# A change to a kernel

A Trainium2 kernel in raw Bass. Each change is traced through the code before it is run; then its result is given, and at the end why.

## The inputs

From the reference program:

~~~python
kernel_name = 'mk_gnn_preln_d2_gnn_r8_59b4fa'
~~~

The reference program's inputs, by name, type and shape:

~~~text
x: float32 [6250, 128]
src: int32 [106250]
dst: int32 [106250]
edge_type_16: int32 [106250]
L0_gnn_W1: float32 [128, 128]
L0_gnn_b1: float32 [128]
L0_gnn_W2: float32 [128, 128]
L0_gnn_b2: float32 [128]
L1_gnn_edge_emb_W: float32 [16, 32]
L1_gnn_msg_W: float32 [128, 160]
L1_gnn_msg_b: float32 [128]
L1_gnn_upd_W: float32 [128, 128]
L1_gnn_upd_b: float32 [128]
L1_gnn_ln_g: float32 [128]
L1_gnn_ln_b: float32 [128]
~~~

## The kernel

This version passes the check below. Parts that the changes do not touch are left out, as marked.

~~~python
import concourse.bass as bass
from concourse import mybir
from contextlib import ExitStack
from collections import namedtuple
P = 128
C = 8
GE = C * P
GROUPS_STEP = 4
STEPS_MAIN = 13
BLOCK_C = GROUPS_STEP * C
GROUPS = 2 * STEPS_MAIN * GROUPS_STEP
Early = namedtuple("Early", "start v blocks groups first")
def gnn_program(nc, N, x, src, dst, first_dst, etype_cols, etype, W1T, b1, W2T, b2, embT, msgWT, msg_b,
# ... lines 14 to 18 left out
    i32 = mybir.dt.int32
    u8 = mybir.dt.uint8
# ... lines 21 to 23 left out
    F = x.shape[1]
    TILES = x.shape[0] // P
    SPILL = 3
    BUCKETS = TILES + SPILL
# ... lines 28 to 34 stand in the diff
    EXTRA = SORTED - B
    FIRST = tuple(n * GROUPS_STEP for n in NB)
    NG = tuple(GROUPS - f for f in FIRST)
# ... lines 38 to 40 left out
    WIN_G, WIN_B = P, 2 * P
    WINDOWS = TILES + 1
    COLS = WINDOWS * P + P
    UNITS = []
    while sum(map(len, UNITS)) < BUCKETS:
        at = sum(map(len, UNITS))
        UNITS.append(range(at, at + (7 if len(UNITS) < 4 else 6)))
    U, J = len(UNITS), 7
# ... lines 49 to 51 left out
    HALVES = ((0, 4), (4, 3))
    STEP = 7
    DIGIT = 16
    HIGHS = WIN_B // DIGIT + 2
    COUNTS = [[]] + [[range(b * GROUPS_STEP, (b + 1) * GROUPS_STEP)] for b in range(NB[0] - 1)]
# ... lines 57 to 59 left out
    COUNTS_BEFORE = [sum(map(len, COUNTS[:b])) for b in range(NB[0] + 1)]
    assert max(map(len, COUNTS)) <= GROUPS_STEP and COLS % DIGIT == 0 and N // DIGIT + HIGHS <= COLS // DIGIT
    STEPS = TILES // STEP
# ... lines 63 to 69 stand in the diff
        PAIR_UNITS.append(range(at, at + (4 if len(PAIR_UNITS) < 4 else 3)))
    PAIR = 2 * U
    PAIRED = NB[1] // 2 * PAIR
    assert PAIR_UNITS[-1][0] == TILES and PAIR_UNITS[-1][-1] - SPILL + 1 >= PAIR_UNITS[-1][0]
    assert len(PAIR_UNITS) == PAIR and sum(map(len, PAIR_UNITS)) == BUCKETS
    NEAR_HALVES = ((0, 4), (4, 3))
    ctx = ExitStack()
    with ctx:
# ... lines 78 to 81 left out
        def placed(name, shape, dt, within, at):
            return nc.alloc_sbuf_tensor_at(name, shape, dt, offset=begins[within] + at)
        def sem(name):
# ... lines 85 to 91 stand in the diff
        h2_tab = nc.dram_tensor("h2_tab", (P, TILES, F), fp32, kind="Internal").ap()
        near_tab = nc.dram_tensor("near_tab", (NB[0], P, BUCKETS, WIN_B), u8, kind="Internal").ap()
# ... lines 94 to 101 left out
        far = sb("far", [P, GROUPS * C])
# ... lines 103 to 106 left out
        first_tile = sb("first_tile", [P, GROUPS], i32)
# ... lines 108 to 117 left out
        far_w = sb("far_w", [P, C])
        fb_idx_cols = sb("fb_idx_cols", [P, C], i32)
        columns_b = sb("columns_b", [P, P], bf16)
# ... lines 121 to 145 left out
        rows_all = sb("rows_all", [P, 2 * C * K3 * F], bf16)
        rows = [rows_all[:, s * C * K3 * F:(s + 1) * C * K3 * F].rearrange("p (c f) -> p c f", f=K3 * F) for s in range(2)]
        rows_f = [rows_all[:, 2 * s * GE:2 * (s + 1) * GE].bitcast(fp32).rearrange("p (c f) -> p c f", f=F) for s in range(2)]
        hot = [sb(f"hot{s}", [P, C, P]) for s in range(2)]
        hot_b = [h[:, :, :].rearrange("p c f -> p (c f)").bitcast(bf16)[:, 0:GE].rearrange("p (c f) -> p c f", f=P)
                 for h in hot]
        src_in_all = sb("src_in_all", [P, 2 * J * P], bf16)
        src_in = [src_in_all[:, s * J * P:(s + 1) * J * P] for s in range(2)]
        src_hot = [sb(f"src_hot{s}", [P, J * P], bf16) for s in range(2)]
        NEAR_IN = 2 * len(PAIR_UNITS[0]) * WIN_B
# ... lines 156 to 163 stand in the diff
        htab = sb("htab", [P, TILES, K3 * F], bf16)
        region_a = sb("region_a", [P, 6300])
        htab2 = placed("htab2", [P, TILES, 2, F], fp32r, "htab", 0)
        BEYOND = TILES * 8 * F - (begins["region_a"] - begins["htab"])
# ... lines 168 to 185 left out
        def carver(region):
            at = [0]
            def take(shape, dt=fp32, size=4):
# ... lines 189 to 206 stand in the diff
        assert BEYOND + RING * NEAR_IN <= 4 * 6300 and 8 * GE + 16 * WIN_B <= 4 * C * K3 * F
        assert begins["dst_all"] + 16 * (WIDES - 1) * WIN_B <= begins["first_tile"]
# ... lines 209 to 211 left out
        message_rest = [placed("message_rest0", [P, J, F], fp32r, "region_a", 2 * WIDE + 2 * MESSAGES),
                        placed("message_rest1", [P, J, F], fp32r, "rows_all", 8 * GE)]
        dst_slots = [placed(f"dst_slots{k}", [P, J, WIN_B], bf16, "dst_all", k * WIDE // 2) for k in range(2)]
        hot_narrow = placed("hot_narrow", [P, C, P], bf16, "rank1", 0)
        spilled = [placed("spilled0", [P, SPILL, 2, F], fp32r, "rel", 0),
# ... lines 217 to 241 stand in the diff
        region_b = sb("region_b", [P, 6528])
        take = carver(region_b)
        BC, T = BLOCK_C, TILES
# ... lines 245 to 253 left out
        take = carver(region_b)
        h_u = [take([P, n, F]) for _ in range(STEPS) for _, n in HALVES]
        take = carver(region_b)
# ... lines 257 to 263 left out
        take = carver(region_b)
# ... lines 265 to 269 left out
        all_w = limits[:, 0, 0:C]
        banks = ctx.enter_context(nc.psum_tensor("banks", [P, 8, 512], fp32))
        sum_ps = [banks[:, 0, 2 * s * P:(2 * s + 1) * P] for s in range(2)]
        count_ps = banks[:, 0, P:P + 1]
        bsum_ps = [[banks[:, k, 0:WIN_B] for k in own] for own in ((1, 3), (1, 4), (1, 1))]
# ... lines 275 to 277 left out
        digits_ps = [banks[0:DIGIT, 2, k * HIGHS:(k + 1) * HIGHS] for k in range(GROUPS_STEP)]
# ... lines 279 to 287 left out
        degree_ps = banks[:, 2, 128:128 + T]
# ... lines 289 to 300 left out
        consts = sem("consts")
        cleared = sem("cleared")
# ... lines 303 to 321 left out
        unit_summed = sem("unit_summed")
# ... lines 323 to 329 left out
        near_widened = sem("near_widened")
# ... lines 331 to 339 left out
        digit_hot_ready = sem("digit_hot_ready")
        digits_done = sem("digits_done")
        digits_ready = sem("digits_ready")
        counted = sem("counted")
# ... lines 344 to 357 left out
        fb_hot = sem("fb_hot")
# ... lines 359 to 382 left out
        h2_stored = sems("h2_stored", 2)
        h2_loaded = sems("h2_loaded", 3)
# ... lines 385 to 389 left out
# ... lines 390 to 397 stand in the diff
# ... lines 398 to 425 left out
            def done(self, ins):
                ins.then_inc(dve_step, 1)
                self.n += 1
            def wait(self):
                self.eng.wait_ge(dve_step, self.base + self.n)
# ... lines 431 to 447 left out
        def tiles(i, h):
            t0, n = HALVES[h]
            return bass.ds(i * STEP + t0, n)
        part = lambda k: slice(k * F, (k + 1) * F)
# ... lines 452 to 535 left out
        LAST = tuple(n * U for n in NB)
# ... lines 537 to 558 left out
        def _(sp):
# ... lines 560 to 579 left out
            def load_types(to, g, done):
# ... lines 581 to 588 stand in the diff
                    sp.wait_ge(rows_scaled, v + 1)
                    sp.dma_start(tab_v[1][:, in_unit(v), :], h_u[v]).then_inc(stored[h], 16)
# ... lines 591 to 761 left out
        def _(pool):
# ... lines 763 to 771 left out
            nc.gpsimd.memset(ones_b[:, :], 1.0).then_inc(consts, 1)
            nc.gpsimd.memset(eps[:, :], EPS).then_inc(consts, 1)
# ... lines 774 to 786 stand in the diff
                                    base=0, pattern=[[1, P]], channel_multiplier=-1).then_inc(consts, 1)
# ... lines 788 to 791 left out
            def clear_sums(layer):
# ... lines 793 to 800 left out
                nc.gpsimd.memset(agg[:, TILES * P:], 0.0).then_inc(sums_cleared, 1)
# ... lines 802 to 804 left out
            def table_complete(layer):
                if layer == 2:
# ... lines 807 to 814 stand in the diff
                        out=to[:, c, :], out_offset=None, in_=tab[layer],
                        in_offset=bass.IndirectOffsetOnAxis(ap=cols[:, c:c + 1], axis=0)).then_inc(done, 16)
            for k, values in enumerate((LOW, HIGH)):
# ... lines 818 to 831 stand in the diff
            def last_sum(i):
                pool.wait_ge(z_scaled, i + 1)
# ... lines 834 to 840 stand in the diff
# ... lines 841 to 871 left out
        def _(act):
            def normalise(i, h, to, func, inp, k):
                t0, n = HALVES[h]
                for j in range(n):
                    t = bass.ds(i * STEP + (t0 + j), 1)
                    last = nc.scalar.activation(to[h][:, j:j + 1, :], inp(j, t), func,
                                                bias=nmr[k][:, t], scale=rstd[k][:, t])
                return last
# ... lines 880 to 883 left out
# ... lines 884 to 890 stand in the diff
# ... lines 891 to 911 left out
            def source_rows(i):
# ... lines 913 to 919 stand in the diff
# ... lines 920 to 1021 left out
            nc.scalar.activation(agg[:, :], ones[:, 0:1].broadcast_to([P, COLS]), ACT.Copy, scale=0.0).then_inc(sums_cleared, 1)
# ... lines 1023 to 1026 left out
            for i in range(STEPS):
                if i == 2:
# ... lines 1029 to 1045 stand in the diff
                    nc.scalar.activation(near[slot][:, at:at + own, :], near_ps[h][:, 0:own, :], ACT.Copy)\
                        .then_inc(near_made, 1)
# ... lines 1048 to 1054 stand in the diff
                for h in range(2):
                    piece = 2 * n + h
                    if piece >= WIDES:
                        before, half = divmod(piece - WIDES, 2)
                        if half == 0:
                            act.wait_ge(half_summed, before + 1)
# ... lines 1061 to 1115 left out
        def _(pe):
            def mm(to, left, right, start=True, stop=True):
                return nc.tensor.matmul(to, left, right, start=start, stop=stop)
# ... lines 1119 to 1130 stand in the diff
                    mm(count_ps, hot_b[s][:, c, :], ones_b[:, 0:1], c == 0, c == C - 1)
# ... lines 1132 to 1163 left out
            def row_tile(first, t):
                return t if t < TILES else bass.ds(first + (t - TILES), 1)
            def near_build(n, h):
# ... lines 1167 to 1171 left out
                    pe.wait_ge(near_made, 2 * n + h - 1)
# ... lines 1173 to 1196 stand in the diff
                t, slots = UNITS[u][j], slice(j * P, (j + 1) * P)
# ... lines 1198 to 1245 left out
            for layer in range(LAYERS):
# ... lines 1247 to 1253 left out
                def summed_unit(n):
# ... lines 1255 to 1261 left out
                    pe.wait_ge(message_rests, n + 1)
# ... lines 1263 to 1274 stand in the diff
                        pe.wait_ge(block_added, OFF[1] + 2 * (pair - 1))
# ... lines 1276 to 1290 left out
                    for h in range(2):
# ... lines 1292 to 1294 left out
                        for j in range(size):
# ... lines 1296 to 1299 left out
                            else:
# ... lines 1301 to 1317 stand in the diff
                        kt = group_at(2, b * U + u + 1) if layer == 2 else None
# ... lines 1319 to 1327 left out
                        if layer == 0 and u == 3:
# ... lines 1329 to 1331 left out
                                sort_before(b + 3)
# ... lines 1333 to 1338 stand in the diff
                        this = Group(layer, k)
                        pe.wait_ge(hot_ready[this.ring], this.done)
                        if this.n > 0:
                            pe.wait_ge(group_added, this.n)
# ... lines 1343 to 1346 left out
                        else:
                            pe.wait_ge(gathered[this.ring], 16 * C * this.done)
                        last = window_sum(layer, this.slot)
                        if layer == 2 and unit_at(k) is not None:
                            i, half = unit_at(k)
                            if EARLY[2][i].blocks:
                                pe.wait_ge(block_added, OFF[2] + EARLY[2][i].blocks)
# ... lines 1354 to 1365 stand in the diff
                        pe.wait_ge(far_ready, 1)
                        mm(flag_ps, far_one[:, 0:1], ones[:, 0:1]).then_inc(setup_done, 1)
                if layer == 2:
                    pe.wait_ge(type_rows_ready, 1)
# ... lines 1370 to 1376 stand in the diff
# ... lines 1377 to 1441 left out
        def _(dve):
# ... lines 1443 to 1454 left out
            def mean_and_var(k):
# ... lines 1456 to 1464 left out
                steps.wait()
                V.scalar_tensor_tensor(out=var[:, own], in0=var[:, own], scalar=1.0 / F, in1=std[:, own],
                                       op0=ALU.mult, op1=ALU.add).then_inc(stats_ready, 1)
            def make_norm(k):
                own = ROW_PARTS[k]
                dve.wait_ge(std_ready, k + 1)
# ... lines 1471 to 1482 stand in the diff
# ... lines 1483 to 1536 left out
            def of_pairs(to, numbers, pairs, op):
                n, size = to.shape[1], to.shape[2]
                return V.tensor_tensor(twos(to), twos(numbers), pairs.unsqueeze(2).broadcast_to([P, n, size // 2, 2]), op)
# ... lines 1540 to 1547 left out
            def sort_same(b, piece):
                cols = slice(b * BC, (b + 1) * BC)
                if piece == 0:
                    steps.done(of_pairs(same, every(tile_flat[:, cols], BC), tile_no[:, cols, :], ALU.is_equal))
                    return
                steps.wait()
                steps.done(V.tensor_tensor(same, same, up_to, ALU.mult))
            def sort_own():
                steps.wait()
                steps.done(V.tensor_tensor(earlier, tile_by_col, before_row.unsqueeze(1).broadcast_to([P, BC, TP]), ALU.mult))
                steps.done(V.tensor_tensor(same[:, :, 0:16], same[:, :, 0:16], same[:, :, 16:32], ALU.add))
# ... lines 1559 to 1564 left out
            def make_digits(k):
                if k == 0:
# ... lines 1567 to 1577 left out
                    steps.done(V.tensor_single_scalar(dst_low.rearrange("p g c -> p (g c)"), dst_all[:, :], DIGIT - 1,
# ... lines 1579 to 1607 stand in the diff
                pair = lambda a: a.unsqueeze(2).broadcast_to([P, BC, 2])
# ... lines 1609 to 1704 left out
            for i in range(STEPS + 1):
# ... lines 1706 to 1712 stand in the diff
                    sort_own()
# ... lines 1714 to 1722 left out
# ... lines 1723 to 1730 stand in the diff
# ... lines 1731 to 1982 left out
            for layer in range(LAYERS):
# ... lines 1984 to 2005 left out
                def block_add(b, groups):
                    blocks = OFF[layer] + b
                    dve.wait_ge(unit_summed, (OFF[1] + added_with(b) if layer == 1 else blocks + 1) * U)
                    ps = pair_ps[b // 2 % 2][:, b % 2, :] if layer == 1 else bsum_ps[layer][b % 2]
                    spill = spill_ps[b // 2 % 2][:, b % 2, :] if layer == 1 and b * U < PAIRED else None
                    window_add(b * GROUPS_STEP, WIN_B, ps, groups, blocks, block_added, spill)
                def groups_before(at):
                    return GOFF[layer] + sum(place <= at - behind for place in PLACES[layer])
                behind = 2 if layer == 0 else 1
                cleared_at = 1 + layer * (2 * STEPS + 1)
                def main(b, first):
# ... lines 2017 to 2044 left out
                    def group_hot(k):
                        this = Group(layer, k)
                        g = this.g
# ... lines 2048 to 2058 stand in the diff
                        else:
                            made.then_inc(hot_ready[this.ring], 1)
                    def group_rows(k):
                        this = Group(layer, k)
                        dve.wait_ge(gathered[this.ring], 16 * C * this.done)
# ... lines 2064 to 2073 stand in the diff
                                make_digit_hot(b)
# ... lines 2075 to 2086 left out
                        elif u == 5:
                            if b + 1 < SORTED:
# ... lines 2089 to 2103 stand in the diff
                            far_edges(u - 3)
                    def copy_spills(pair):
                        if pair == 0:
                            dve.wait_ge(edges_in, EDGE_LOADS + 32)
                        else:
                            dve.wait_ge(unit_summed, OFF[1] * U + pair * PAIR)
# ... lines 2110 to 2168 left out
                    if layer == 2 and b == NB[2] - 1:
                        message_rests_of(LAST[2] - 1)
                owns = []
                unrolled(NB[layer], main)
                for at in range(LAST[layer] - behind, LAST[layer]):
                    if group_at(layer, at) is not None:
                        group_add(group_at(layer, at), OFF[layer] + NB[layer] - 1)
                block_add(NB[layer] - 1, groups_before(LAST[layer]))
# ... lines 2177 to 2186 left out
                with dve.If(far_n > 0):
# ... lines 2188 to 2194 left out
                    def fb_group(g, first):
# ... lines 2196 to 2200 left out
                        if layer == 2:
                            dve.wait_ge(fb_types_done, g + 1)
                            V.tensor_tensor(rows_f[0], type_ps, rows_f[0], ALU.add).then_inc(fb_pre, 1)
                        if layer == 0:
                            V.tensor_copy(all_w, dst_all[:, bass.ds(g * C, C)])
                        V.tensor_copy(far_w[:, :], far[:, bass.ds(g * C, C)]).then_inc(fb_added, 1)
                        def fb_window(w, first):
# ... lines 2208 to 2215 stand in the diff
                            V.tensor_single_scalar(far_w[:, :], far_w[:, :], float(-P), op=ALU.add).then_inc(fb_added, 1)
# ... lines 2217 to 2219 left out
                            if layer == 0:
                                V.tensor_tensor(deg[:, bass.ds(w, 1)], deg[:, bass.ds(w, 1)], count_ps, ALU.add).then_inc(fb_added, 1)
# ... lines 2222 to 2281 left out
    N, F = a["x"].shape
    E = a["src"].shape[0]
    assert (GROUPS - 1) * GE < E <= GROUPS * GE
    rows = -(-N // P) * P
# ... lines 2286 to 2314 left out
~~~

## The check

Each version is built for the chip and then run in the instruction-level simulator with its race detector on. The run must end, and the outputs must be finite and agree with the reference within bounds. A version can fail by a data race, a semaphore race, a deadlock, NaN or inf, wrong values, a read of memory that it has not written, or a refusal by the build. The simulator fills memory that was never written with NaN and refuses most reads of bytes that still belong to an earlier tile.

## Change 1, to the kernel above

~~~diff
--- before.py
+++ after.py
@@ -28,7 +28,7 @@
     ETD, TYPES = embT.shape
     LAYERS = 3
     B = STEPS_MAIN
-    NB = (B + 6, B + 6, B + 2)
+    NB = (B + 5, B + 5, B + 2)
     STORED = NB[2]
     OFF = (0, NB[0], NB[0] + NB[1])
     SORTED = max(NB)
@@ -63,7 +63,7 @@
     EPS = 1e-5
     K3 = 3
     PAIRS_FROM = min(FIRST) * C
-    NEAR_SLOTS, RING, WIDES = 3, 6, 3
+    NEAR_SLOTS, ROW_SLOTS, RING, WIDES = 2, 3, 6, 3
     PAIR_UNITS = []
     while sum(map(len, PAIR_UNITS)) < BUCKETS:
         at = sum(map(len, PAIR_UNITS))
@@ -85,7 +85,7 @@
             return ctx.enter_context(nc.semaphore(name))
         def sems(name, n):
             return [sem(f"{name}{k}") for k in range(n)]
-        tab = [nc.dram_tensor(f"table{k}", (TILES * P, F if k > 0 else K3 * F), fp32 if k > 0 else bf16,
+        tab = [nc.dram_tensor(f"table{k}", (TILES * P, F), fp32,
                               kind="Internal").ap() for k in range(LAYERS)]
         tab_v = [t.rearrange("(t p) f -> p t f", p=P) for t in tab]
         parts_tab = nc.dram_tensor("parts_tab", (P, TILES, K3 * F), bf16, kind="Internal").ap()
@@ -156,8 +156,8 @@
         type_f = placed("type_f", [P, K3, F], fp32, "src_in_all", 4 * WIN_B * 4)
         type_p = placed("type_p", [P, K3, F], bf16, "src_in_all", 16 * WIN_B + 4 * K3 * F)
         assert 16 * WIN_B + 6 * K3 * F <= 8 * J * P and 8 * F <= 16 * WIN_B
-        hot_end = hot[0][:, C // 2:C, :].rearrange("p c f -> p (c f)").bitcast(bf16)
-        from_hot = [h[:, :].rearrange("p (j f) -> p j f", f=P) for h in (*src_hot, hot_end[:, 0:J * P])]
+        from_hot_end = placed("from_hot_end", [P, J * P], bf16, "rows_all", 8 * GE)
+        from_hot = [h[:, :].rearrange("p (j f) -> p j f", f=P) for h in (*src_hot, from_hot_end)]
         agg = sb("agg", [P, COLS])
         x_or_cnt = sb("x_or_cnt", [P, COLS])
         xres = x_or_cnt[:, 0:TILES * F].rearrange("p (t f) -> p t f", f=F)
@@ -189,18 +189,35 @@
                 a, at[0] = carve(region, at[0], shape, dt, size)
                 return a
             return take
+        NEAR, BC = 4 * J * WIN_B, BLOCK_C
+        dst_hot = [placed(f"dst_hot{k}", [P, J, WIN_B], bf16, "x_or_cnt", k * NEAR // 2) for k in range(2)]
+        dst_hot.append(src_in_all[:, :].rearrange("p (j f) -> p j f", f=WIN_B))
+        near = [placed("near0", [P, J, WIN_B], fp32r, "x_or_cnt", NEAR), placed("near1", [P, J, WIN_B], fp32r, "region_a", BEYOND)]
+        near_bytes = [placed("near_bytes0", [P, J * WIN_B], u8, "x_or_cnt", 2 * NEAR),
+                      placed("near_bytes1", [P, J * WIN_B], u8, "region_a", BEYOND + NEAR)]
         take = carver(region_a)
-        dst_hot = [take([P, J, WIN_B], bf16, 2) for _ in range(2)]
-        dst_hot.append(src_in_all[:, :].rearrange("p (j f) -> p j f", f=WIN_B))
-        near = [take([P, J, WIN_B], bf16, 2) for _ in range(NEAR_SLOTS)]
-        BC = BLOCK_C
+        take([P, (BEYOND + NEAR + NEAR // 4) // 4])
         code_i = take([P, 3 * BUCKETS], i32)
         code_f = take([P, 2, BUCKETS])
         code_T = take([BUCKETS, 2 * P], bf16, 2)
         sort_small = take([P, 4, BC])
         split_codes = [take([P, 2 * BC, 2], fp16, 2) for _ in range(2)]
         slot_pairs = take([P, BC, 2], fp16, 2)
-        take_low = placed("take_low", [DIGIT, DIGIT // 2, P], fp32, "region_a", (4 * 6300 - 4 * DIGIT // 2 * P) // 32 * 32)
+        take_low = take([DIGIT, 2 * P - DIGIT])
+        spilled_first = placed("spilled_first", [P, SPILL, 2, F], fp32r, "x_or_cnt", 2 * NEAR + NEAR // 4)
+        COUNT_SPACE = 2 * NEAR + NEAR // 4 + 4 * GROUPS * C
+        count2 = placed("count2", [DIGIT, COLS // DIGIT], fp32, "x_or_cnt", COUNT_SPACE)
+        digit_hot = placed("digit_hot", [P, 2 * GROUPS_STEP * 2 * C, HIGHS], bf16, "x_or_cnt", COUNT_SPACE + 1664)
+        dst_high = placed("dst_high", [P, GROUPS, C], i32, "x_or_cnt", 2 * NEAR + NEAR // 4)
+        dst_low = placed("dst_low", [P, GROUPS, C], i32, "x_or_cnt", COUNT_SPACE + 1664)
+        far_block = placed("far_block", [P, EXTRA * BLOCK_C], fp32, "x_or_cnt", COUNT_SPACE + 1664)
+        assert COUNT_SPACE + 1664 + 8 * GROUPS_STEP * C * HIGHS <= 4 * COLS and 4 * COLS // DIGIT <= 1664
+        assert 8 * SPILL * F <= 4 * GROUPS * C <= 8 * GROUPS_STEP * C * HIGHS
+        digits = placed("digits", [P, GROUPS, 2, C], bf16, "far", 0)
+        base_high = placed("base_high", [P, GROUPS], i32, "rows_all", 8 * GE + 2 * J * P)
+        block_high = placed("block_high", [P, GROUPS], i32, "rows_all", 8 * GE + 2 * J * P + 448)
+        digit_pairs = placed("digit_pairs", [P, 2 * GROUPS_STEP * 2 * C, 2], bf16, "rows_all", 8 * GE + 2 * J * P + 896)
+        assert 8 * GE + 2 * J * P + 896 + 16 * GROUPS_STEP * C <= 2 * 2 * C * K3 * F and 4 * GROUPS <= 448
         near_in = [placed(f"near_in{k}", [P, NEAR_IN], u8, "region_a", BEYOND + k * NEAR_IN) for k in range(RING)]
         near_wide = [placed(f"near_wide{k}", [P, 4, WIN_B], fp32r, "dst_all", 16 * k * WIN_B) for k in range(WIDES - 1)]
         near_wide.append(placed(f"near_wide{WIDES - 1}", [P, 4, WIN_B], fp32r, "rows_all", 8 * GE))
@@ -217,25 +234,15 @@
                    placed("spilled1", [P, SPILL - 1, 2, F], fp32r, "rank1", 0),
                    placed("spilled2", [P, 1, 2, F], fp32r, "src_in_all", 0)]
         assert 8 * SPILL * F <= 4 * GROUPS * C and 8 * (SPILL - 1) * F <= 4 * BLOCK_COLS
-        count2 = placed("count2", [DIGIT, COLS // DIGIT], fp32, "x_or_cnt", 0)
-        digits = placed("digits", [P, GROUPS, 2, C, 2], bf16, "x_or_cnt", 2048)
-        dst_high = placed("dst_high", [P, GROUPS, C], i32, "x_or_cnt", 2048 + 64 * GROUPS)
-        dst_low = placed("dst_low", [P, GROUPS, C], i32, "x_or_cnt", 2048 + 96 * GROUPS)
-        base_high = placed("base_high", [P, GROUPS], i32, "x_or_cnt", 2048 + 128 * GROUPS)
-        block_high = placed("block_high", [P, GROUPS], i32, "x_or_cnt", 2048 + 132 * GROUPS)
-        digit_hot = placed("digit_hot", [P, 2 * GROUPS_STEP * 2 * C, HIGHS], bf16, "x_or_cnt", 2048 + 136 * GROUPS)
-        near_bytes = [placed(f"near_bytes{k}", [P, J * WIN_B], u8, "x_or_cnt", 2048 + 136 * GROUPS + 5120 + k * J * WIN_B)
-                      for k in range(2)]
-        far_block = placed("far_block", [P, EXTRA * BLOCK_C], fp32, "x_or_cnt", 2048 + 64 * GROUPS)
         types_wide = placed("types_wide", [GROUPS, GE], i32, "x_or_cnt", 0)
         types_row = placed("types_row", [GROUPS, GE], bf16, "rank1", 0)
         assert 2 * GE <= 4 * BLOCK_COLS
         assert 2 * WIDE + 3 * MESSAGES <= 4 * 6300 and 8 * GE + MESSAGES <= 4 * C * K3 * F
         assert WIDE <= 4 * (GROUPS * C) + 10 * BLOCK_COLS
-        take = carver(region_a)
-        hslot = [take([P, n, F]) for _, n in HALVES]
-        take([P, 2 * J * WIN_B - STEP * F])
-        rslot = [take([P, n, F]) for _, n in HALVES]
+        hslot = [[placed(f"hslot{k}{h}", [P, n, F], fp32, "region_a" if k < 2 else "hot0",
+                         (BEYOND + 4 * F * STEP * k if k < 2 else 0) + 4 * F * at)[:, :, :] for h, (at, n) in enumerate(HALVES)]
+                 for k in range(ROW_SLOTS)]
+        assert 8 * F * STEP <= NEAR and 4 * F * STEP <= 4 * C * P
         wide = HALVES[0][1]
         take = carver(region_a)
         h_t, r_t, o_t = ([take([P, wide, F]) for _ in range(4)] for _ in range(3))
@@ -390,8 +397,8 @@
         norm_ready = sem("norm_ready")
         h_ready = sems("h_ready", 2)
         rest_h = sems("rest_h", 2)
-        second_h = sems("second_h", 2)
-        parts_ready = sems("parts_ready", 2)
+        rows_stored = sems("rows_stored", ROW_SLOTS)
+        spill_copied = sem("spill_copied")
         out_ready = sem("out_ready")
         stored = sems("stored", 2)
         out_stored = sems("out_stored", 3)
@@ -581,8 +588,8 @@
                 sp.dma_start(to, group_types[bass.ds(g, 1), :].broadcast_to([P, GE])).then_inc(done, 16)
             def store_first(i):
                 for h in range(2):
-                    sp.wait_ge(parts_ready[h], i + 1)
-                    sp.dma_start(tab_v[0][:, tiles(i, h), :], htab[:, tiles(i, h), :]).then_inc(stored[h], 16)
+                    sp.wait_ge(h_ready[h], 2 * i + 1)
+                    sp.dma_start(tab_v[0][:, tiles(i, h), :], hslot[i % ROW_SLOTS][h]).then_inc(rows_stored[i % ROW_SLOTS], 16)
             def store_rows():
                 for v in range(NV):
                     h = UNITS_POST[v][1]
@@ -774,13 +781,13 @@
             nc.gpsimd.memset(ones[:, :], 1.0).then_inc(consts, 1)
             nc.gpsimd.memset(below[:, :], 1.0).then_inc(cleared, 1)
             nc.gpsimd.memset(ident[:, :], 0.0).then_inc(cleared, 1)
-            nc.gpsimd.memset(take_low[:, :, :], 0.0).then_inc(cleared, 1)
+            nc.gpsimd.memset(take_low, 0.0).then_inc(cleared, 1)
             nc.gpsimd.memset(up_to, 1.0).then_inc(cleared, 1)
             pool.wait_ge(cleared, CLEARED)
             nc.gpsimd.affine_select(out=up_to, in_=up_to, compare_op=ALU.is_ge, fill=0.0,
                                     base=0, pattern=[[1, BC], [-1, BC]], channel_multiplier=0).then_inc(consts, 1)
-            nc.gpsimd.affine_select(out=take_low[:, :, :], in_=take_low[:, :, :], compare_op=ALU.not_equal, fill=1.0,
-                                    base=0, pattern=[[-DIGIT, DIGIT // 2], [1, P]], channel_multiplier=-1).then_inc(consts, 1)
+            nc.gpsimd.affine_select(out=take_low, in_=take_low, compare_op=ALU.not_equal, fill=1.0,
+                                    base=DIGIT - P, pattern=[[1, 2 * P - DIGIT]], channel_multiplier=-1).then_inc(consts, 1)
             nc.gpsimd.affine_select(out=ident[:, :], in_=ident[:, :], compare_op=ALU.not_equal, fill=1.0,
                                     base=0, pattern=[[-1, P]], channel_multiplier=1).then_inc(consts, 1)
             nc.gpsimd.affine_select(out=below[:, :], in_=below[:, :], compare_op=ALU.is_gt, fill=0.0,
@@ -807,8 +814,12 @@
                     for k in range(2):
                         pool.wait_ge(y_stored[k], 16 * len(range(k, NV, 2)))
                     return
+                if layer == 0:
+                    for k in range(ROW_SLOTS):
+                        pool.wait_ge(rows_stored[k], 32 * len(range(k, STEPS, ROW_SLOTS)))
+                    return
                 for h in range(2):
-                    pool.wait_ge(stored[h], 16 * STEPS * (layer + 1))
+                    pool.wait_ge(stored[h], 16 * STEPS)
             def gather(layer, to, cols, done):
                 for c in range(C):
                     nc.gpsimd.indirect_dma_start(
@@ -818,14 +829,6 @@
                 for own, value in runs(values):
                     last = nc.gpsimd.memset(limits[:, k, own], float(value))
             last.then_inc(cleared, 1)
-            for i in range(STEPS):
-                for h in range(2):
-                    pool.wait_ge(rest_h[h], i + 1)
-                    nc.gpsimd.tensor_copy(htab[:, tiles(i, h), part(1)], rslot[h]).then_inc(second_h[h], 1)
-                for h in range(2):
-                    pool.wait_ge(second_h[h], i + 1)
-                    nc.gpsimd.tensor_tensor(htab[:, tiles(i, h), part(2)], rslot[h], htab[:, tiles(i, h), part(1)], ALU.subtract)\
-                        .then_inc(parts_ready[h], 1)
             def add_rows(z, v):
                 n = len(tiles_of(v))
                 return nc.gpsimd.tensor_tensor(z[:, 0:n, :], z[:, 0:n, :], xres[:, in_unit(v), :], ALU.add)
@@ -834,7 +837,7 @@
                 pool.wait_ge(x_biased, NV)
                 add_rows(z_of(i), ORDER[2][i]).then_inc(out_ready, 1)
             for layer in range(LAYERS):
-                to = rows_f if layer else rows
+                to = rows_f
                 for k in range(NG[layer]):
                     this = Group(layer, k)
                     if k == 0:
@@ -884,7 +887,7 @@
             def first_parts(i, h, layer, what, value):
                 what.then_inc(h_ready[h], 1)
                 act.wait_ge(h_ready[h], i * 2 + (layer * 2 * STEPS + 1))
-                nc.scalar.activation(htab[:, tiles(i, h), part(0)], value[h], ACT.Copy).then_inc(h_ready[h], 1)
+                nc.scalar.activation(htab2[:, tiles(i, h), 0, :], value[h], ACT.Copy).then_inc(h_ready[h], 1)
             x_tiles = lambda j, t: xres[:, t, :]
             def make_rows():
                 act.wait_ge(code_T_stored, 32 * STORED)
@@ -913,7 +916,7 @@
                 act.wait_ge(norm_known, i + 1)
                 if i == 0:
                     for h in range(2):
-                        act.wait_ge(stored[h], 16 * STEPS * 2)
+                        act.wait_ge(stored[h], 16 * STEPS)
                 if 2 <= i < NE[1]:
                     act.wait_ge(turn_done, i - 1)
                     act.wait_ge(h2_made, i - 1)
@@ -1029,17 +1032,28 @@
                     make_std(1)
                 if i in (0, SOONER):
                     act.wait_ge(norm_ready, 1 if i == 0 else 2)
+                own = hslot[i % ROW_SLOTS]
+                if i >= ROW_SLOTS:
+                    act.wait_ge(rows_stored[i % ROW_SLOTS], 32 * (i // ROW_SLOTS))
                 for h in range(2):
-                    if i > 0:
-                        act.wait_ge(rest_h[h], i)
-                    first_parts(i, h, 0, normalise(i, h, hslot, ACT.Relu, x_tiles, 0), hslot)
+                    if i >= ROW_SLOTS:
+                        act.wait_ge(rest_h[h], i - ROW_SLOTS + 1)
+                    first_parts(i, h, 0, normalise(i, h, own, ACT.Relu, x_tiles, 0), own)
             def near_of(n):
                 slot, m = n % NEAR_SLOTS, len(UNITS[n % U])
-                if n == 2:
+                if n == 0:
                     for h in range(2):
-                        act.wait_ge(parts_ready[h], STEPS)
+                        act.wait_ge(rest_h[h], STEPS)
+                    for k in range(ROW_SLOTS):
+                        act.wait_ge(rows_stored[k], 32 * len(range(k, STEPS, ROW_SLOTS)))
                 if n >= NEAR_SLOTS:
                     act.wait_ge(unit_summed, n - NEAR_SLOTS + 1)
+                if n % U == 5:
+                    act.wait_ge(digits_ready, 1)
+                    act.wait_ge(unit_summed, n // U * U)
+                    first = act.value_load(first_tile[0:1, bass.ds(n // U * GROUPS_STEP, 1)], min_val=0, max_val=TILES - SPILL)
+                    nc.scalar.activation(spilled_first[:, :, :, :], htab2[:, bass.ds(first, SPILL), :, :], ACT.Copy)\
+                        .then_inc(spill_copied, 1)
                 for h, (at, most) in enumerate(NEAR_HALVES):
                     own = min(most, m - at)
                     act.wait_ge(near_built, 2 * n + h + 1)
@@ -1048,7 +1062,7 @@
                 act.wait_ge(near_made, 2 * n + 2)
                 if n >= 2:
                     act.wait_ge(near_stored[n % 2], 16 * (n // 2))
-                nc.scalar.activation(near_bytes[n % 2][:, 0:m * WIN_B], near[slot][:, 0:m, :].rearrange("p j f -> p (j f)"), ACT.Copy)\
+                nc.scalar.activation(near_bytes[n % 2][:, 0:m * WIN_B], near[slot][:, 0:m, :].bitcast(fp32).rearrange("p j f -> p (j f)"), ACT.Copy)\
                     .then_inc(bytes_made, 1)
             def widen(n):
                 act.wait_ge(near_loaded[ring_slot(n)], 16 * (n // RING + 1))
@@ -1119,12 +1133,7 @@
             def window_sum(layer, s):
                 to = sum_ps[s if layer else 0]
                 for c in range(C):
-                    if layer:
-                        last = mm(to, rows_f[s][:, c, :], hot[s][:, c, :], c == 0, c == C - 1)
-                        continue
-                    for k in range(K3):
-                        last = mm(to, rows[s][:, c, part(k)], hot_b[s][:, c, :],
-                                  (c, k) == (0, 0), (c, k) == (C - 1, K3 - 1))
+                    last = mm(to, rows_f[s][:, c, :], hot[s][:, c, :], c == 0, c == C - 1)
                 return last
             def window_count(s):
                 for c in range(C):
@@ -1173,24 +1182,22 @@
                 for j in range(at, min(at + most, len(UNITS[u]))):
                     last = mm(near_ps[h][:, j - at, :], from_hot[slot][:, j, :], dst_hot[slot][:, j, :])
                 last.then_inc(near_built, 1)
-            def near_sum(to, from_, first, u, buckets):
-                for j in buckets:
-                    t = UNITS[u][j]
-                    for k in range(K3):
-                        last = mm(to, htab[:, row_tile(first, t), part(k)], from_[:, j, :],
-                                  (t, k) == (0, 0), (t, k) == (BUCKETS - 1, K3 - 1))
-                return last
             def wide_sum(to, table, from_, start, stop):
                 for k in range(2):
                     last = mm(to, table[:, k, :], from_, start and k == 0, stop and k == 1)
                 return last
-            def near_add(n, h, first):
+            def near_add(n, h):
                 b, u = divmod(n, U)
                 at, most = NEAR_HALVES[h]
                 pe.wait_ge(near_made, 2 * n + h + 1)
                 if u == 0 and h == 0 and b >= 2:
                     pe.wait_ge(block_added, b - 1)
-                last = near_sum(bsum_ps[0][b % 2], near[n % NEAR_SLOTS], first, u, range(at, min(at + most, len(UNITS[u]))))
+                for j in range(at, min(at + most, len(UNITS[u]))):
+                    t = UNITS[u][j]
+                    if t == TILES:
+                        pe.wait_ge(spill_copied, b + 1)
+                    last = wide_sum(bsum_ps[0][b % 2], htab2[:, t, :, :] if t < TILES else spilled_first[:, t - TILES, :, :],
+                                    near[n % NEAR_SLOTS][:, j, :], t == 0, t == BUCKETS - 1)
                 if h == 1:
                     last.then_inc(unit_summed, 1)
             def pick(c, u, j):
@@ -1263,12 +1270,12 @@
                     for j in range(len(UNITS[u])):
                         last = slot_sum(message_rest, n, j, False, True)
                     last.then_inc(unit_summed, 1)
-                def near_unit(n, before, now):
+                def near_unit(n):
                     for h in range(2):
                         if n < NB[0] * U:
                             near_build(n, h)
                         if n > 0:
-                            near_add(n - 1, h, before if n % U == 0 else now)
+                            near_add(n - 1, h)
                 def loaded_unit(n):
                     pair, s = divmod(n, PAIR)
                     if s == 0 and pair >= 2:
@@ -1301,17 +1308,15 @@
                                 t = PAIR_UNITS[s][at + j]
                                 last = wide_sum(to, htab2[:, t, :, :], from_[:, j, :, :], t == 0, t == TILES - 1)
                         last.then_inc(half_summed if h == 0 else unit_summed, 1)
-                before = None
                 def step(b, first):
-                    nonlocal before
                     c = Count(pe, layer, b, first)
-                    if layer != 1:
+                    if layer == 2:
                         c.first_tile = pe.value_load(first_tile[0:1, bass.ds(b * GROUPS_STEP, 1)], min_val=0,
                                                      max_val=TILES - SPILL)
                     for u in range(U):
                         k = group_at(layer, b * U + u)
                         if layer == 0:
-                            near_unit(b * U + u, before, c.first_tile)
+                            near_unit(b * U + u)
                         elif layer == 1:
                             loaded_unit(b * U + u)
                             early_products(b * U + u)
@@ -1333,6 +1338,7 @@
                             if b + 1 < SORTED:
                                 sort_table(b + 2)
                         if layer == 0 and u == 7 and b + 1 < STORED:
+                            pe.wait_ge(counted, COUNTS_BEFORE[b + 1])
                             sort_turn(b + 2)
                         if k is None:
                             continue
@@ -1354,12 +1360,11 @@
                             for j, t in enumerate(half_tiles(i, half)):
                                 last = mm(spare_ps[j], agg[:, nodes_of(t)], wu[:, :])
                         last.then_inc(summed[this.ring], 1)
-                    before = c.first_tile if layer != 1 else None
                     if layer == 0 and b == NB[0] - 1:
-                        near_unit(NB[0] * U, before, before)
+                        near_unit(NB[0] * U)
                         pe.wait_ge(counted, COUNTS_BEFORE[NB[0]])
                         for k in range(DIGIT // 2):
-                            last = mm(degree_ps, take_low[:, k, :],
+                            last = mm(degree_ps, take_low[:, P - DIGIT * (k + 1):2 * P - DIGIT * (k + 1)],
                                       count2[:, 0:TILES * P // DIGIT].rearrange("p (t k) -> p t k", k=DIGIT // 2)[:, :, k],
                                       k == 0, k == DIGIT // 2 - 1)
                         last.then_inc(degree_done, 1)
@@ -1370,7 +1375,7 @@
                 if layer < 2:
                     if layer == 0:
                         for h in range(2):
-                            pe.wait_ge(parts_ready[h], STEPS)
+                            pe.wait_ge(rest_h[h], STEPS)
                     else:
                         pe.wait_ge(rest_made, NV)
                         mm(setup_ps[:, 0:F], emb[:, :, :].rearrange("e k t -> e (k t)"), wt[:, :]).then_inc(setup_done, 1)
@@ -1471,12 +1476,11 @@
                 chained(lambda: V.reciprocal(rstd[0][:, own], std[:, own]))
                 V.scalar_tensor_tensor(out=nmr[0][:, own], in0=mean[:, own], scalar=-1.0, in1=rstd[0][:, own],
                                        op0=ALU.mult, op1=ALU.mult).then_inc(norm_ready, 1)
-            def rests(i, layer, value, first=False):
+            def rests(i, layer, value):
                 for h in range(2):
                     dve.wait_ge(h_ready[h], i * 2 + (layer * 2 * STEPS + 2))
-                    if not (first and layer == 0):
-                        dve.wait_ge(parts_ready[h], i + layer * STEPS)
-                    V.tensor_tensor(rslot[h], value[h], htab[:, tiles(i, h), part(0)], ALU.subtract).then_inc(rest_h[h], 1)
+                    V.tensor_tensor(htab2[:, tiles(i, h), 1, :], value[h], htab2[:, tiles(i, h), 0, :].bitcast(fp32), ALU.subtract)\
+                        .then_inc(rest_h[h], 1)
             def split_over_partitions(value, p0, p1, p2, f0, f1, mask, to):
                 chained(lambda: V.tensor_copy(p0, value),
                         lambda: V.tensor_tensor(f0, value, p0, ALU.subtract),
@@ -1579,29 +1583,40 @@
                                                       op=ALU.bitwise_and))
                     return
                 steps.wait()
-                size = [P, GROUPS, C, 2]
-                V.tensor_copy(digits[:, :, 0, :, :], dst_low[:, :, :].unsqueeze(3).broadcast_to(size))
-                V.tensor_tensor(digits[:, :, 1, :, :], dst_high[:, :, :].unsqueeze(3).broadcast_to(size),
-                                block_high[:, :].unsqueeze(2).unsqueeze(3).broadcast_to(size), ALU.subtract).then_inc(digits_ready, 1)
+                V.tensor_copy(digits[:, :, 0, :], dst_low[:, :, :])
+                V.tensor_tensor(digits[:, :, 1, :], dst_high[:, :, :], block_high[:, :].unsqueeze(2).broadcast_to([P, GROUPS, C]),
+                                ALU.subtract).then_inc(digits_ready, 1)
+            def digit_runs(b):
+                return COUNTS[b][0:1] + [range(COUNTS[b][1][0], COUNTS[b][-1][-1] + 1)] if len(COUNTS[b]) > 1 else COUNTS[b]
+            def pair_digits(b):
+                dve.wait_ge(digits_ready, 1)
+                if b > 1:
+                    dve.wait_ge(digit_hot_ready, b - 1)
+                at = 0
+                for groups in digit_runs(b):
+                    n = len(groups) * 2 * C
+                    steps.done(V.tensor_copy(digit_pairs[:, at:at + n, :], digits[:, groups[0]:groups[-1] + 1, :, :]
+                                             .rearrange("p g d c -> p (g d c)").unsqueeze(2).broadcast_to([P, n, 2])))
+                    at += n
             def make_digit_hot(b):
                 dve.wait_ge(digits_ready, 1)
                 if b > 1:
                     dve.wait_ge(digits_done, b - 1)
+                steps.wait()
                 at = 0
-                for groups in (COUNTS[b][0:1] + [range(COUNTS[b][1][0], COUNTS[b][-1][-1] + 1)] if len(COUNTS[b]) > 1 else COUNTS[b]):
+                for groups in digit_runs(b):
                     n = len(groups) * 2 * C
-                    pairs = digits[:, groups[0]:groups[-1] + 1, :, :, :].rearrange("p g d c two -> p (g d c) two")
-                    last = of_pairs(digit_hot[:, at:at + n, :], columns_b[:, 0:HIGHS].unsqueeze(1).broadcast_to([P, n, HIGHS]), pairs,
-                                    ALU.is_equal)
+                    last = of_pairs(digit_hot[:, at:at + n, :], columns_b[:, 0:HIGHS].unsqueeze(1).broadcast_to([P, n, HIGHS]),
+                                    digit_pairs[:, at:at + n, :], ALU.is_equal)
                     at += n
                 last.then_inc(digit_hot_ready, 1)
-            def add_counts(b):
+            def add_count(b, k):
+                if COUNTS_BEFORE[b] + k > 0:
+                    dve.wait_ge(counted, COUNTS_BEFORE[b] + k)
                 dve.wait_ge(digits_done, b)
-                for k, groups in enumerate(COUNTS[b]):
-                    at = dve.value_load(base_high[0:1, groups[0]:groups[0] + 1], min_val=0, max_val=N // DIGIT)
-                    if COUNTS_BEFORE[b] + k > 0:
-                        dve.wait_ge(counted, COUNTS_BEFORE[b] + k)
-                    V.tensor_tensor(count2[:, bass.ds(at, HIGHS)], count2[:, bass.ds(at, HIGHS)], digits_ps[k], ALU.add)                        .then_inc(counted, 1)
+                g = COUNTS[b][k][0]
+                at = dve.value_load(base_high[0:1, g:g + 1], min_val=0, max_val=N // DIGIT)
+                V.tensor_tensor(count2[:, bass.ds(at, HIGHS)], count2[:, bass.ds(at, HIGHS)], digits_ps[k], ALU.add).then_inc(counted, 1)
             def sort_codes(b, k, own=None):
                 rank = rank1[:, bass.ds(b * BC, BC)]
                 near, spill = (sort_small[:, i, :] for i in (0, 2))
@@ -1706,7 +1721,7 @@
                 if i == 2:
                     make_norm(1)
                 if i < STEPS:
-                    rests(i, 0, hslot, i == 0)
+                    rests(i, 0, hslot[i % ROW_SLOTS])
                 if i < 2:
                     sort_same(0, i)
                 elif i == 2:
@@ -1723,8 +1738,8 @@
             make_hots(0)
             sort_same(1, 0)
             sort_same(1, 1)
-            def make_hot(layer, s, cols):
-                to = hot[s][:, :, :] if layer else hot_b[s]
+            def make_hot(s, cols, counts=False):
+                to = hot_b[s] if counts else hot[s][:, :, :]
                 return V.tensor_tensor(to, columns_b[:, :].unsqueeze(1).broadcast_to([P, C, P]),
                                        cols.unsqueeze(2).broadcast_to([P, C, P]), ALU.is_equal)
             all_of = lambda row, v: row[:, :].unsqueeze(1).broadcast_to([P, len(tiles_of(v)), F])
@@ -2048,11 +2063,13 @@
                         if this.n >= 2:
                             ring, done = this.two_before()
                             dve.wait_ge(summed[ring], done)
+                        if this.n == 0:
+                            dve.wait_ge(rows_stored[2], 32 * len(range(2, STEPS, ROW_SLOTS)))
                         at = g * C - PAIRS_FROM
                         if layer == 2 and k > 0:
                             before = Group(layer, k - 1)
                             dve.wait_ge(hot_ready[before.ring], before.done)
-                        made = of_pairs((hot_b[this.slot], hot[this.slot], hot_narrow)[layer][:, :, :], every(columns_b, C),
+                        made = of_pairs((hot_narrow if layer == 2 else hot[this.slot])[:, :, :], every(columns_b, C),
                                         rel_pairs[:, at:at + C, :], ALU.is_equal)
                         if layer == 2:
                             made.then_inc(hot_narrow_ready, 1)
@@ -2064,10 +2081,13 @@
                         dve.wait_ge(types_done, k + 1)
                         V.tensor_tensor(rows_f[this.slot], type_ps, rows_f[this.slot], ALU.add).then_inc(pre_ready[k % 4], 1)
                     def sort_step(u):
+                        counts = len(COUNTS[b])
                         if u == 0:
                             if b == 0:
                                 sort_own()
                                 sort_ranks(1)
+                            else:
+                                pair_digits(b)
                             if b + 1 < SORTED:
                                 owns.append(sort_codes(b + 1, 0))
                             if b > 0:
@@ -2089,15 +2109,23 @@
                                 dve.wait_ge(table_done, b + 2)
                             if b + 2 < SORTED:
                                 sort_first(b + 3)
-                            if b > 0:
-                                add_counts(b)
+                            if counts > 0:
+                                add_count(b, 0)
                             if b + 1 < SORTED:
                                 sort_slots(b + 1, b + 2)
+                            if counts > 1:
+                                add_count(b, 1)
                             if b + 2 < SORTED:
                                 sort_same(b + 2, 0)
-                        elif u == 6 and b + 2 < SORTED:
-                            sort_same(b + 2, 1)
-                            sort_own()
+                            if counts > 2:
+                                add_count(b, 2)
+                        elif u == 6:
+                            if b + 2 < SORTED:
+                                sort_same(b + 2, 1)
+                            if counts > 3:
+                                add_count(b, 3)
+                            if b + 2 < SORTED:
+                                sort_own()
                         elif u == 7 and b + 2 < SORTED:
                             sort_ranks(b + 2)
                         if b == NB[0] - 1 and u >= 3:
@@ -2208,8 +2236,8 @@
                             at = g * WINDOWS + w + (layer * FB_ALL + 1)
                             dve.wait_ge(fb_added, g * ADDS + w * 3 + (layer * ADDS * GROUPS + 1))
                             if layer == 0:
-                                make_hot(layer, 1, all_w)
-                            make_hot(layer, 0, far_w[:, :]).then_inc(fb_hot, 1)
+                                make_hot(1, all_w, counts=True)
+                            make_hot(0, far_w[:, :]).then_inc(fb_hot, 1)
                             dve.wait_ge(fb_hot, at)
                             if layer == 0:
                                 V.tensor_single_scalar(all_w, all_w, float(-P), op=ALU.add)
~~~

### Trace

1. Hunks in order.
- NB goes from (19,19,15) to (18,18,15).
- ROW_SLOTS is new and NEAR_SLOTS becomes 2. tab[0] becomes fp32 with F columns.
- from_hot[2] moves to rows_all.
- near, near_bytes, dst_hot, count2, digits and digit_hot move. hslot gets three slots. rslot is gone.
- rows_stored and spill_copied replace second_h and parts_ready.
- take_low becomes a sliding matrix.
- Pool loses its split loop. ACT and DVE write htab2 directly.
- ACT copies spilled tiles. PE sums near with fp32r.
- DVE gets digit_pairs, and its count additions are spread over steps. Layer 0 groups use fp32 rows and hots.

2. Sizes. rows_f takes 2*GE bf16 for C rows of F fp32, so 4096 = 32F and F = 128. `PAIR_UNITS[-1][0] == TILES` fits U = 8, BUCKETS = 52, TILES = 49, STEPS = 7. UNITS is four sevens and four sixes; unit 7 is tiles 46..51.

3. region_a. htab holds 49*768 = 37632 bytes and htab2 50176. With region_a directly behind, BEYOND is 12544. near1 is 12544..19712 and near_bytes1 19712..21504. The carved rest is 624+416+512+512+512+128+960 = 3664 bytes (3680 if 624 rounds to 640), ending at 25184 at most, against 25200. It fits by at least 16 bytes.

4. x_or_cnt has COLS = 6528, or 26112 bytes. dst_hot is 0..7168, near0 7168..14336, near_bytes0 14336..16128, dst_high and spilled_first from 16128 (3328 and 3072 bytes), count2 19456..21088, digit_hot 21120..25728. No live pair collides except dst_high/spilled_first, dst_low/digit_hot and far_block/digit_hot; the first and the last are taken below.

5. rows_all has 12288 bytes. rows_f ends at 8192. from_hot_end is 8192..9984, base_high 9984, block_high 10432, digit_pairs 10880..11392. Layer 0 gathers now fill only rows_f, so the old bf16 rows[1] (6144..12288) no longer reaches these. Removing the K3 branch of window_sum closes this.

6. Do hslot turns hold? Slot i%3 is read by ACT's copy into htab2, by DVE `rests` and by the SP store. At i = 3 ACT waits rows_stored[0] >= 32 and rest_h >= 1; at i = 6, rows_stored[0] >= 64 and rest_h >= 4. Each store adds 16 per half, 32 per step, and the next store on that semaphore needs h_ready of the waiting step. No partial sum of two steps can meet the wait. Slot 2 lies on hot0 (3584 of 4096 bytes). group_hot at n == 0 waits rows_stored[2] >= 64, steps 2 and 5, and the DVE's own reads come earlier with semaphores behind them.

7. Is h_ready enough for store_first? It waits 2i+1, which first_parts reaches on the normalise itself; the copy brings 2i+2. Pool table_complete(0) waits 96, 64 and 64 for steps {0,3,6}, {1,4}, {2,5}: 32*3, 32*2, 32*2. For layer 1, stored[h] now receives only store_rows, seven per half, hence 16*STEPS. Both counts agree.

8. near1 overlays hslots 0 and 1. near_of(0) waits rest_h >= 7 and every rows_stored total, before ACT writes any near. near0 overlays xres, whose normalise reads are also finished, since rest_h >= 7 needs h_ready 14. DVE make_hots(0) follows the loop whose rests(6) waits h_ready >= 14, so dst_hot does not cut into x.

9. Two near slots. near_of(2) waits unit_summed >= 1. PE makes that in near_unit(1), after near_build(1), before near_build(2). near_add(1) needs near_made 3 and 4, which need only near_built 3 and 4. No circle appears. Middle trip n = 70: wait 69, issued inside near_unit(69). Last n = 143: wait 142, issued in near_unit(142). near_bytes parity follows near_stored[n%2] as before.

10. Spills. At n = 5 ACT waits digits_ready 1 (dst_high has been read by then) and unit_summed 0. At n = 13 it waits unit_summed >= 8, so block 0's tiles 49..51 were summed. PE meets t == 49 in unit 7, j = 3, half 0, and waits spill_copied >= b+1. ACT has rest_h >= 7 from n = 0, so both parts of htab2 are complete. The start is tile 0 and the stop tile 51, one group per bsum bank; block_added still guards reuse.

11. Operands. wide_sum uses htab2 fp32r against near fp32r. ACT writes both rounded forms and DVE writes part 1 into the fp32r tensor; the bytes copy and the subtraction bitcast to fp32. Layer 0 window_sum has rows_f and hot, both fp32. Fallback: make_hot(1, counts=True) writes hot_b[1] bf16 for the counts, hot[0] fp32 for the sums. Types match.

12. take_low. Ones stand at j = 112 + p. Slice k starts at 112 - 16k, so m = p + 16k, what the old pattern gave. k = 7 starts at 0 and k = 0 ends at 240. In bounds.

13. Digits. pair_digits(b) waits digit_hot_ready >= b-1, so the previous read of digit_pairs is over; make_digit_hot does steps.wait after the copies. At most 7 groups, in blocks 1 to 16, make 112 of 128 entries; block 17 has 8 and fills all 128. Additions k = 0..3 each wait counted before and digits_done b. PE waits counted >= COUNTS_BEFORE[b+1] before sort_turn(b+2) at u == 7; all DVE additions stand at u 5 and 6, needing digits made earlier. There is no cycle, and the bank-2 read is off before that write. For b = 0, COUNTS[0] is empty and the wait is zero.

14. Does make_digits write its x_or_cnt areas while x tiles 31..47 are live? Its place in the loop is left out, as is the clearing of count2. The printed lines do not decide it.

15. far_block now shares bytes with digit_hot. At b = 17 far_edges(0) runs at u == 3, while digits_done 17 is waited for by DVE only at u == 5. Whether an early piece writes far_block is left out. digits on `far` is last read by pair_digits(17) at u == 0, on the same DVE queue. What writes `far` earlier is not shown.

16. near_bytes1 now lies under near_in[3] and near_in[4]. Loads of layer 1 need the stored table; their gate is left out. NB[1] = 18 is even, so PAIRED = 144 covers every block and the odd remainder vanishes.

17. Weighing. No printed line shows a fault, and semaphore totals, spaces and types agree. The riskiest new access is ACT's write of spilled_first over the tiles PE reads, closed by `act.wait_ge(unit_summed, n // U * U)` and spill_copied. The remaining doubt is the reuse of digit_hot bytes by far_block and of late x tiles, which would appear as a data race. A pass is the forecast.

Verdict before the run: it passes the check (chance of passing: 66 in 100).

### Result

The version failed with a data race.

~~~text
RaceCondition: Single-core race (core 0)
READ(spilled2_89) without proper synchronization with prior op WRITE(src_in_all) that updates src_loaded0 to 16, but this READ only waited on src_loaded0 >= 0. The prior op is SDMA packets on HWDGE queue of SP (qSPDynamicHW) engines 0,1,2,3,4,5,6,7,8,9,10,11,12,13,14,15 (#409 on engine 0).
Prior Instruction I-872 :  SP DMACopy wait:S[near_widened]>=288 out=[dt.bfloat16@src_in_all_set:[[1792, 128], [1, 896]]] in=[dt.bfloat16@src_tab_set:[[0, 128], [1, 896]]] queue=qSPDynamicHW mode=Copy oob_is_err=True cce_op=AluOpType.bypass single_packet=False ant_dge_precooked=True  update:S[src_loaded0]+=16
Current Instruction I-16414 :  PE Matmult out=[dt.float32@banks_set+2816:[[4096, 128], [1, 256]]] in=[dt.float32r@near_wide2_77_set+256:[[1024, 128], [1, 256]], dt.float32r@spilled2_89_set:[[256, 128], [1, 128]]] start_tensor_calc=False stop_tensor_calc=False tile_size=(128, 128) tile_position=(0, 0) 
~~~

## Trying a fix

A PE matmul reads `spilled2` after an SP load of `src_in_all` that waits near_widened >= 288 and raises src_loaded0; the PE wait on src_loaded0 is 0. With `NB[1]` = 18 there are 18 * 8 * 2 = 288 widened pieces. Piece 287 uses `near_wide2` (287 % 3 = 2), and its matmul reads the last spill tile. That matmul itself needs piece 287 widened, so the load's gate opens before the read. With 19 blocks, `PAIRED` = 144 left an unpaired block, whose widenings likely came after the spill reads; `NB = (B + 5, B + 5, B + 2)` removed that cover. The repair must order the load after the read or separate their bytes. The load's lines are left out, so `spilled2` moves to the tail behind `xres`: 25088 + 1024 = 26112 bytes, exactly `4 * COLS`.

~~~diff
--- before.py
+++ after.py
@@ -233,5 +233,6 @@
         spilled = [placed("spilled0", [P, SPILL, 2, F], fp32r, "rel", 0),
                    placed("spilled1", [P, SPILL - 1, 2, F], fp32r, "rank1", 0),
-                   placed("spilled2", [P, 1, 2, F], fp32r, "src_in_all", 0)]
+                   placed("spilled2", [P, 1, 2, F], fp32r, "x_or_cnt", 4 * TILES * F)]
+        assert 4 * TILES * F + 8 * F <= 4 * COLS
         assert 8 * SPILL * F <= 4 * GROUPS * C and 8 * (SPILL - 1) * F <= 4 * BLOCK_COLS
         types_wide = placed("types_wide", [GROUPS, GE], i32, "x_or_cnt", 0)
~~~

The layer 2 source load and `spilled2` no longer share bytes, and `xres` ends where the new tile begins. The tail overlaps the end of `digit_hot` (21120 to 25728), but DVE waits digits_done for the last count block before `copy_spills` likely writes there in layer 1. The risks are a left-out user of those last 1024 bytes, and a similar race on `rel`, `rank1` or another buffer that this first fault hid. These leave a pass a little more likely than not. Chance of passing: 60 in 100.

The patched version deadlocked.

~~~text
DeadlockException: Deadlock detected!
simulate(): machine quiescent with 50 timeline(s) still parked — deadlock:
  core 0 I-16614: parked on DeviceAcquire { device: Engine { engine: PE, component: WAIT_STAGE }, role: OTHER, parts: DeviceParts { mask: 65535, mode: 0 } }
  core 0 I-16614: parked on SemWait { wait: SyncWait { sync_type: semaphore, id: 201, ant_name: Some("sums_ready"), wait_mode: sem_ge_imm, wait_value: Some(2), wait_reg: None }, receive_overhead_ns: 29 }
  core 0 I-16615: parked on DeviceAcquire { device: Engine { engine: PE, component: WAIT_STAGE }, role: OTHER, parts: DeviceParts { mask: 65535, mode: 0 } }
  core 0 I-16616: parked on DeviceAcquire { device: Engine { engine: PE, component: WAIT_STAGE }, role: OTHER, parts: DeviceParts { mask: 65535, mode: 0 } }
[cut]
~~~

### A second try, on top of the first

The first fault is gone: PE is past the matmul that raced, and a deadlock it hid now shows. PE is parked on sums_ready >= 2; the message is cut, so DVE's own wait is not shown. Blocks 16 and 17 of layer 1 are summed as one pair, complete only at unit_summed (18 + 18) * 8 = 288. DVE likely adds a pair in the block after it, which with 18 blocks no longer exists. The tail adds only `NB[layer] - 1`: block 17, or a group before it, likely waits block_added >= 18 + 17 = 35, while block 16 was never added and the count stays at 34. `NB = (B + 5, B + 5, B + 2)` set this off. The repair must add every block left over by `main`, in order, before the tail's group additions; recording calls of `block_add` adds none twice.

~~~diff
--- before.py
+++ after.py
@@ -2020,5 +2020,7 @@
                             last = add_sum(z_of(i)[:, 2 * half + j, :], spare_ps[j], t)
                         last.then_inc(z2_made, 1)
+                blocks_in = []
                 def block_add(b, groups):
+                    blocks_in.append(b)
                     blocks = OFF[layer] + b
                     dve.wait_ge(unit_summed, (OFF[1] + added_with(b) if layer == 1 else blocks + 1) * U)
@@ -2200,4 +2202,7 @@
                 owns = []
                 unrolled(NB[layer], main)
+                for missed in range(NB[layer] - 1):
+                    if missed not in blocks_in:
+                        block_add(missed, groups_before(LAST[layer] - 1))
                 for at in range(LAST[layer] - behind, LAST[layer]):
                     if group_at(layer, at) is not None:
~~~

Block 16 is added after the pair is complete and before block 17, so block_added climbs from 34 to 36 and the tail can raise sums_ready. With `behind` = 1, groups_before(LAST[1] - 1) counts exactly the group additions already written. The risks are that `main` is not traced with plain block numbers, that the parked wait has another cause, or that a layer 2 race on a spill buffer follows. The fit with the parity change favours a pass moderately. Chance of passing: 62 in 100.

The patched version passed the check.

The run confirms that `main` left at least one block of layer 1 unadded: with none missed, the patch would have added nothing and the deadlock would stand. That it was block 16, and when `main` adds a pair, were guesses at left-out lines. Both faults are cured, though the patched version was not run on a chip. The price is the last 1024 bytes of `x_or_cnt`; the first patch adds no wait.

## Why change 1 failed

The rule for the race: a DMA may overwrite bytes that another engine's compute instruction reads only after the last such read has completed, so here, with no barrier between the two, a wait of the issuing engine must imply that read. The pages on the overview and on DMA in the Trainium skill agree: engines run independently, and the sequencer's wait gates the DMA. A chip can be harmed too, if the load lands first.

No other printed wait helps. For the last piece ACT's `divmod(piece - WIDES, 2)` gives (142, 0), which proves only half 0 of unit 142 summed. With 19 blocks the same line, for the last piece of 304, asked for half 0 of unit 150, well past the spill reads of unit 143. That the load waited for all 304 pieces then is inferred, since its line is left out.

The rule for the deadlock: a wait for at least a count needs enough increments to reach that count, none of which depends on the waiter getting past the wait. `block_add(18, ...)` used to be the tail's only printed block addition, and `main` had a trip after the last pair. With 18 blocks the last pair ends with `main` itself, so the tail most likely owes both of its blocks; the lines of `main` that would settle it are left out.

The trace in hindsight. Step 16 saw the parity change and closed it as harmless: "the odd remainder vanishes". It never asked what the remainder protected. The wait of the load is not in the printed code, only in the message, but the placement of `spilled2` on `src_in_all` was, and so was `WIDES = 3` with ACT's wait, which shows that even all widenings do not prove the last sums.

Step 17's claim that "semaphore totals, spaces and types agree" was therefore false. It also placed "the remaining doubt" on far_block and late x tiles; the patched version leaves both as they were and passes the check, and `src_in_all` was never traced as a spill store.

Parity also touched the tail. The printed `block_add(NB[layer] - 1, groups_before(LAST[layer]))` adds one block, while a pair's two sums are complete together. That `main` could not have added both was not provable from the printed lines, but the question was open to ask; the second run showed the deadlock and the third that additions were missing.

Step 13's "At most 7 groups" rests on COUNTS lines that are left out.

To carry over. When a change alters the parity of a paired loop's trip count, list what the unpaired last trip did: additions it carried out, and final semaphore totals that implied earlier reads were over. Recompute, with the ring depth, what the new total proves about buffers that share bytes.
